# Constant setup on the Pool engine of a raw-Bass latent-attention post-layernorm block: order, waits and semaphore counts, seen with the start-up phase around it

A Trainium2 kernel in raw Bass, reviewed for correctness before it was run.

## The reference

~~~python
import numpy as np
import jax
import jax.numpy as jnp
def _softmax(x, axis=-1):
    return jax.nn.softmax(x, axis=axis)
def _gelu(x):
    return jax.nn.gelu(x, approximate=True)
def _silu(x):
    return jax.nn.silu(x)
def _sigmoid(x):
    return jax.nn.sigmoid(x)
def _layernorm(x, axis=-1, eps=1e-05):
    m = jnp.mean(x, axis=axis, keepdims=True)
    v = jnp.var(x, axis=axis, keepdims=True)
    return (x - m) / jnp.sqrt(v + eps)
def _scatter_add(tgt, idx, src, axis=0):
    return tgt.at[idx].add(src)
def _segment_sum(src, seg, n):
    return jax.ops.segment_sum(src, seg, n)
kernel_name = 'mk_seq_postln_d1_jaxref_r8_20f42c'
def setup_inputs(seed: int=0):
    np.random.seed(seed)
    _w = jnp.asarray
    def _L0_attn_setup():
        import jax, jax.numpy as jnp
        import numpy as np
        import math
        B, T, E = (1, 256, 128)
        H = 16
        D = E // H
        L = 64
        key = jax.random.key(seed)
        ks = jax.random.split(key, 7)
        s = lambda fan: 1.0 / math.sqrt(fan)
        return {'hidden_states': jax.random.normal(ks[0], (B, T, E), dtype=jnp.float32), 'Wq': jax.random.normal(ks[1], (E, E), dtype=jnp.float32) * s(E), 'Wk_down': jax.random.normal(ks[2], (L, E), dtype=jnp.float32) * s(E), 'Wv_down': jax.random.normal(ks[3], (L, E), dtype=jnp.float32) * s(E), 'q_to_latent': jax.random.normal(ks[4], (H, D, L), dtype=jnp.float32) * s(D), 'v_up': jax.random.normal(ks[5], (H, L, D), dtype=jnp.float32) * s(L), 'Wout': jax.random.normal(ks[6], (E, E), dtype=jnp.float32) * s(E)}
    _L0_attn_in = _L0_attn_setup()
    def _L0_ffn_setup():
        import jax, jax.numpy as jnp
        import numpy as np
        FP8_MAX = 448.0
        SCALE = 1.0
        _FP8_DTYPE = getattr(jnp, 'float8_e4m3fn', jnp.float16)
        def quantize_e4m3(t, scale):
            return jnp.clip(t / scale, -FP8_MAX, FP8_MAX).astype(_FP8_DTYPE)
        key = jax.random.key(seed)
        kx, kw = jax.random.split(key)
        B, N, C, F = (8, 512, 128, 128)
        x = jax.random.normal(kx, (B, N, C), dtype=jnp.float32)
        weight = jax.random.normal(kw, (F, C), dtype=jnp.float32) * 0.02
        bias = jnp.zeros((F,), dtype=jnp.float32)
        return {'x': x, 'weight': weight, 'bias': bias}
    _L0_ffn_in = _L0_ffn_setup()
    _d = {'L0_attn_hidden_states': _L0_attn_in['hidden_states'], 'L0_attn_Wq': _L0_attn_in['Wq'], 'L0_attn_Wk_down': _L0_attn_in['Wk_down'], 'L0_attn_Wv_down': _L0_attn_in['Wv_down'], 'L0_attn_q_to_latent': _L0_attn_in['q_to_latent'], 'L0_attn_v_up': _L0_attn_in['v_up'], 'L0_attn_Wout': _L0_attn_in['Wout'], 'L0_ffn_weight': _L0_ffn_in['weight'], 'L0_ffn_bias': _L0_ffn_in['bias']}
    _x0 = _d['L0_attn_hidden_states']
    _d['L0_attn_hidden_states'] = jax.random.normal(jax.random.fold_in(jax.random.key(seed), 1), (1, 2048, 128), dtype=_x0.dtype)
    del _x0
    return _d
def reference(L0_attn_hidden_states, L0_attn_Wq, L0_attn_Wk_down, L0_attn_Wv_down, L0_attn_q_to_latent, L0_attn_v_up, L0_attn_Wout, L0_ffn_weight, L0_ffn_bias):
    def _L0_attn_ref(hidden_states, Wq, Wk_down, Wv_down, q_to_latent, v_up, Wout):
        import jax, jax.numpy as jnp
        import numpy as np
        import math
        B, T, E = (1, 256, 128)
        H = 16
        D = E // H
        L = 64
        b, t, e = hidden_states.shape
        h, d, l = q_to_latent.shape
        Q = (hidden_states @ Wq.T).reshape(b, t, h, d)
        latent_k = hidden_states @ Wk_down.T
        latent_v = hidden_states @ Wv_down.T
        q_lat = jnp.einsum('bthd,hdl->bthl', Q, q_to_latent)
        logits = jnp.einsum('bthl,bsl->bhts', q_lat, latent_k) / math.sqrt(l)
        causal = jnp.tril(jnp.ones((t, t), dtype=bool))
        logits = jnp.where(causal[None, None], logits, jnp.float32(-1e+30))
        attn = jax.nn.softmax(logits, axis=-1)
        ctx_lat = jnp.einsum('bhts,bsl->bhtl', attn, latent_v)
        heads = jnp.einsum('bhtl,hld->bthd', ctx_lat, v_up)
        out = heads.reshape(b, t, h * d) @ Wout.T
        return out
    def _L0_ffn_ref(x, weight, bias):
        import jax, jax.numpy as jnp
        import numpy as np
        FP8_MAX = 448.0
        SCALE = 1.0
        _FP8_DTYPE = getattr(jnp, 'float8_e4m3fn', jnp.float16)
        def quantize_e4m3(t, scale):
            return jnp.clip(t / scale, -FP8_MAX, FP8_MAX).astype(_FP8_DTYPE)
        B, N, C = x.shape
        x2d = x.reshape(B * N, C)
        x_mat = quantize_e4m3(x2d, SCALE).astype(jnp.float16)
        w_mat = quantize_e4m3(weight, SCALE).astype(jnp.float16)
        out2d = (x_mat @ w_mat.T).astype(jnp.float32) * (SCALE * SCALE)
        out2d = out2d + bias
        return out2d.reshape(B, N, -1)
    x = L0_attn_hidden_states
    x = _layernorm(x + _L0_attn_ref(x, L0_attn_Wq, L0_attn_Wk_down, L0_attn_Wv_down, L0_attn_q_to_latent, L0_attn_v_up, L0_attn_Wout), axis=-1)
    x = _layernorm(x + _L0_ffn_ref(x, L0_ffn_weight, L0_ffn_bias), axis=-1)
    return x
_drawn_inputs = setup_inputs
def setup_inputs(seed=0):
    import zlib
    import numpy as np
    out = dict(_drawn_inputs(seed))
    spreads = {'L0_ffn_bias': (0.0, 0.1)}
    factors = {}
    for name, (base, spread) in spreads.items():
        noise = np.random.default_rng([zlib.crc32(name.encode()), seed]).standard_normal(out[name].shape)
        drawn = base * np.exp(spread * noise) if base else spread * noise
        out[name] = jnp.asarray(drawn.astype(out[name].dtype))
    for name, factor in factors.items():
        out[name] = (out[name] * factor).astype(out[name].dtype)
    return out
~~~

## The kernel before

This version failed with a data race:

~~~text
RaceCondition: Serialization hazard (Pool instruction with Q7 core 4 writing SBUF partitions 64-79 then Pool instruction with Q7 core 0 writing SBUF partitions 64-79): the earlier instruction is Pool instruction #12 and engine Pool is only synchronized with Pool instructions through #4 when the current instruction issues; two Q7 cores both reading, or both writing, the same 16 SBUF partitions at the same time can corrupt data and hang the Pool engine (seen on trn2 hardware). Make the Pool engine wait for the earlier instruction's completion before it issues the current one.
Earlier instruction:
I-353 :  PL Memset out=[dt.bfloat16@zero_w_set:[[32, 128], [1, 32]]] mode=Const constant=0  update:S[constants]++1
Current instruction:
I-354 :  PL Memset out=[dt.bfloat16@k_aug_set+393216:[[6144, 32], [1, 6144]]] mode=Const constant=16256  update:S[constants]++1
~~~

~~~python
import concourse.bass as bass
from concourse import mybir
from contextlib import ExitStack
def postln_block_kernel(nc, x, xT, wqT, wk_down, wv_down, q2lT, v_upT, woutT, ffn_wT, ffn_bias, out):
    f32, bf16, f16 = mybir.dt.float32, mybir.dt.bfloat16, mybir.dt.float16
    fp8 = mybir.dt.float8e4
    ALU, ACT, AX = mybir.AluOpType, mybir.ActivationFunctionType, mybir.AxisListType
    T, E = x.shape
    L = wk_down.shape[0]
    H = 16
    D = E // H
    BT = 128
    NB = T // BT
    CW = 512
    NC = T // CW
    BC = CW // BT
    PARTS = 3
    ROWS = PARTS * PARTS * D
    AUG = ROWS + PARTS
    VW = 32
    SCALE = 1.0 / 8.0
    EPS = 1e-5
    assert L == 64 and ROWS == 72
    S_TILES = [(i, c, min(CW, (i + 1) * BT - c * CW)) for i in range(NB) for c in range(i // BC + 1)]
    NS = len(S_TILES)
    GROUPS = [(c, g) for c in range(NC) for g in range(c + 1)]
    NG = len(GROUPS)
    NT = BC * NG
    UNROLL = 3
    S_RING, T_RING, P_RING = 3, 2, 8
    assert NS == NT and NT % P_RING == 0 and (UNROLL * NS) % S_RING == 0 and H % UNROLL == 1
    def offset(c, j):
        return max(0, j - BC * c) * BT
    S_CUTS = [0, 5, 10, 15, 20, 25, 30, 35, 40, 40, 40]
    with ExitStack() as ctx:
        def sb(name, shape, dt=f32):
            return ctx.enter_context(nc.sbuf_tensor(name, shape, dt))
        def sem(name):
            return ctx.enter_context(nc.semaphore(name))
        x_sb = sb("x_sb", [BT, NB, E])
        xT_sb = sb("xT_sb", [E, T])
        wqT_sb = sb("wqT_sb", [E, E])
        wk_sb = sb("wk_sb", [L, E])
        wv_sb = sb("wv_sb", [L, E])
        q2l_sb = sb("q2l_sb", [L, E])
        vup_sb = sb("vup_sb", [L, E])
        wout_sb = sb("wout_sb", [E, E])
        wf_sb = sb("wf_sb", [E, E])
        bias_sb = sb("bias_sb", [BT, E])
        wkh_sb = sb("wkh_sb", [E, E])
        wvh_sb = sb("wvh_sb", [E, E])
        full = sb("full", [E, 2, CW])
        rest = sb("rest", [E, 2, CW])
        q_parts = sb("q_parts", [E, PARTS, T], bf16)
        k_parts = sb("k_parts", [E, PARTS, T], bf16)
        q_aug = sb("q_aug", [AUG, UNROLL, T], bf16)
        k_aug = sb("k_aug", [96, UNROLL, T], bf16)
        v_all = sb("v_all", [BT, NB, E])
        v_head = sb("v_head", [BT, UNROLL, NB, VW])
        probs = sb("probs", [BT, P_RING, CW])
        ctx_sb = sb("ctx_sb", [BT, 2, CW])
        heads = sb("heads", [BT, NB, E])
        tile_max = sb("tile_max", [BT, NB, BC])
        neg_max = sb("neg_max", [BT, NB])
        max_rest = sb("max_rest", [BT, NB])
        max_parts = sb("max_parts", [BT, PARTS, NB], bf16)
        max_rows = sb("max_rows", [PARTS * NB, BT], bf16)
        recip = sb("recip", [BT, NB])
        sel = sb("sel", [BT, D + 1])
        ident_f = sb("ident_f", [BT, BT])
        ident_b = sb("ident_b", [BT, BT], bf16)
        mask = sb("mask", [BT, BT], bf16)
        zero_w = sb("zero_w", [BT, VW], bf16)
        w8 = sb("w8", [E, 2, E], fp8)
        w_t = sb("w_t", [E, 4, E])
        w_q = sb("w_q", [E, E], bf16)
        heads_t = sb("heads_t", [E, 2, CW])
        z = sb("z", [BT, NB, E])
        y = sb("y", [BT, NB, E])
        y8 = sb("y8", [BT, NB, E], fp8)
        y_b = sb("y_b", [BT, NB, E], bf16)
        y_t = sb("y_t", [E, 2, CW], bf16)
        f_h = sb("f_h", [BT, NB, E], f16)
        stats = sb("stats", [BT, 2, NB, 6])
        mv = sb("mv", [BT, 2, NB, 2])
        dev = sb("dev", [BT, 2, NB])
        rstd = sb("rstd", [BT, 2, NB])
        eps = sb("eps", [BT, 1])
        s_bank = [ctx.enter_context(nc.psum_tensor(f"s_bank{n}", [BT, CW], f32)) for n in range(S_RING)]
        t_bank = [ctx.enter_context(nc.psum_tensor(f"t_bank{n}", [BT, CW], f32)) for n in range(T_RING)]
        o_bank = [ctx.enter_context(nc.psum_tensor(f"o_bank{n}", [BT, CW], f32)) for n in range(2)]
        misc = ctx.enter_context(nc.psum_tensor("misc", [BT, CW], f32))
        turned = misc[:, 0:NB * (D + 1)].rearrange("p (b d) -> p b d", d=D + 1)
        max_t = misc[0:PARTS * NB, 256:256 + BT // 2].bitcast(bf16)
        q_dram = nc.dram_tensor("q_parts_dram", [PARTS, E, T], bf16, kind="Internal").ap()
        k_dram = nc.dram_tensor("k_parts_dram", [PARTS, E, T], bf16, kind="Internal").ap()
        x_loaded = sem("x_loaded")
        w_loaded = sem("w_loaded")
        tail_loaded = sem("tail_loaded")
        constants = sem("constants")
        folded = sem("folded")
        folded_sb = sem("folded_sb")
        projected = sem("projected")
        evacuated = sem("evacuated")
        part1 = sem("part1")
        rest_done = sem("rest_done")
        part2 = sem("part2")
        part3 = sem("part3")
        parts_stored = sem("parts_stored")
        def head_sems(name):
            return [sem(f"{name}{b}") for b in range(UNROLL)]
        qk_loaded = head_sems("qk_loaded")
        max_loaded = head_sems("max_loaded")
        s_ready = head_sems("s_ready")
        s_reduced = head_sems("s_reduced")
        max_ready = head_sems("max_ready")
        max_split = head_sems("max_split")
        max_turned = head_sems("max_turned")
        max_copied = head_sems("max_copied")
        t_ready = head_sems("t_ready")
        t_exped = head_sems("t_exped")
        masked = head_sems("masked")
        v_ready = head_sems("v_ready")
        p_used = head_sems("p_used")
        o_copied = head_sems("o_copied")
        ctx_turned = head_sems("ctx_turned")
        normalised = head_sems("normalised")
        HEAD_SEMS = [qk_loaded, max_loaded, s_ready, s_reduced, max_ready, max_split, max_turned, max_copied,
                     t_ready, t_exped, masked, v_ready, p_used, o_copied, ctx_turned, normalised]
        recip_ready = sem("recip_ready")
        t_h = sem("t_h")
        t_hsb = sem("t_hsb")
        t_attn = sem("t_attn")
        t_z = sem("t_z")
        t_stat = sem("t_stat")
        t_mv = sem("t_mv")
        t_dev = sem("t_dev")
        t_rstd = sem("t_rstd")
        t_y = sem("t_y")
        t_y8 = sem("t_y8")
        t_yb = sem("t_yb")
        t_yt = sem("t_yt")
        t_ytsb = sem("t_ytsb")
        t_f = sem("t_f")
        t_fh = sem("t_fh")
        t_w = sem("t_w")
        t_y8b = sem("t_y8b")
        stored = sem("stored")
        CONSTANTS = 12
        QK_LOADS, MAX_LOADS = 16 * PARTS * (PARTS + 1), 16 * PARTS
        block = ctx.enter_context(nc.Block())
        banks = s_bank + t_bank + o_bank
        @block.sync
        def _(sp):
            sp.dma_start(xT_sb[:], xT).then_inc(x_loaded, 16)
            sp.dma_start(wqT_sb[:], wqT).then_inc(w_loaded, 16)
            sp.dma_start(wk_sb[:], wk_down).then_inc(w_loaded, 16)
            sp.dma_start(wv_sb[:], wv_down).then_inc(w_loaded, 16)
            sp.dma_start(q2l_sb[:], q2lT).then_inc(w_loaded, 16)
            sp.dma_start(vup_sb[:], v_upT).then_inc(w_loaded, 16)
            for c in range(NC):
                for n, (src, dst) in enumerate([(q_parts, q_dram), (k_parts, k_dram)]):
                    sp.wait_ge(part3, 2 * c + n + 1)
                    sp.dma_start(dst[:, :, c * CW:(c + 1) * CW].rearrange("p e t -> e p t"),
                                 src[:, :, c * CW:(c + 1) * CW]).then_inc(parts_stored, 16)
            sp.wait_ge(parts_stored, 16 * 2 * NC)
            def load_head(h, b):
                for i in range(PARTS):
                    r = i * PARTS * D
                    sp.dma_start(k_aug[r:r + PARTS * D, b, :],
                                 k_dram[:, bass.ds(h * D, D), :]).then_inc(qk_loaded[b], 16)
                    for j in range(PARTS):
                        sp.dma_start(q_aug[r + j * D:r + j * D + D, b, :],
                                     q_dram[i, bass.ds(h * D, D), :]).then_inc(qk_loaded[b], 16)
            def load_max(b):
                sp.wait_ge(max_copied[b], 1)
                for p in range(PARTS):
                    sp.dma_start(q_aug[ROWS + p:ROWS + p + 1, b, :].rearrange("o (n t) -> o n t", t=BT),
                                 max_rows[p * NB:(p + 1) * NB, :]).then_inc(max_loaded[b], 16)
            sp.wait_ge(constants, CONSTANTS)
            load_head(0, 0)
            load_head(1, 1)
            load_max(0)
            def step(h, b, more):
                nxt, old = (b + 1) % UNROLL, (b + 2) % UNROLL
                if more:
                    sp.wait_ge(o_copied[b], 2)
                    sp.wait_ge(ctx_turned[b], 1)
                    sp.wait_ge(v_ready[nxt], 1)
                    for sems in HEAD_SEMS:
                        sp.sem_clear(sems[old])
                    load_head(h + 2, old)
                load_max(nxt)
            with sp.Fori(0, (H - 1) // UNROLL - 1) as it:
                for k in range(UNROLL):
                    step(it * UNROLL + k, k, True)
            for h in range(H - 1 - UNROLL, H - 1):
                step(h, h % UNROLL, h + 2 < H)
            for g in range(NC):
                sp.wait_ge(stored, 16 * (g + 1))
        @block.gpsimd
        def _(pool):
            pool.dma_start(x_sb[:], x.rearrange("(b p) e -> p b e", p=BT)).then_inc(tail_loaded, 16)
            pool.dma_start(wout_sb[:], woutT).then_inc(tail_loaded, 16)
            pool.dma_start(wf_sb[:], ffn_wT).then_inc(tail_loaded, 16)
            pool.dma_start(bias_sb[:], ffn_bias.rearrange("(o e) -> o e", o=1).broadcast_to([BT, E])).then_inc(tail_loaded, 16)
            done = 0
            def const(ins, wait=None):
                ins.then_inc(constants, 1)
            const(pool.memset(ident_f[:], 0.0))
            const(pool.memset(mask[:], 0.0))
            const(pool.memset(sel[:], 0.0))
            const(pool.memset(zero_w[:], 0.0))
            const(pool.memset(k_aug[64:96, :, :], 1.0))
            const(pool.memset(v_head[:], 0.0))
            const(pool.memset(eps[:], EPS))
            pool.wait_ge(constants, 7)
            const(pool.affine_select(out=ident_f[:], in_=ident_f[:], compare_op=ALU.not_equal, fill=1.0,
                                     base=0, pattern=[[-1, BT]], channel_multiplier=1))
            const(pool.affine_select(out=mask[:], in_=mask[:], compare_op=ALU.is_ge, fill=-1e30,
                                     base=0, pattern=[[-1, BT]], channel_multiplier=1))
            const(pool.memset(v_head[:, :, :, D:D + 1], 1.0))
            pool.wait_ge(constants, 10)
            const(pool.tensor_copy(ident_b[:], ident_f[:]))
            pool.wait_ge(constants, 11)
            sel_src = ident_f[:].rearrange("p (q r) -> p r q", q=4)
            const(pool.memset(zero_w[:], 0.0))
            def copy_values(h, b):
                pool.tensor_copy(v_head[:, b, :, 0:D], v_all[:, :, bass.ds(h * D, D)]).then_inc(v_ready[b], 1)
            def split_max(b, first=False):
                done = max_split[b]
                pool.wait_ge(max_ready[b], 1)
                if not first:
                    pool.wait_ge(max_turned[(b + 2) % UNROLL], 1)
                pool.tensor_copy(max_parts[:, 0, :], neg_max[:]).then_inc(done, 1)
                pool.wait_ge(done, 1)
                pool.tensor_tensor(max_rest[:], neg_max[:], max_parts[:, 0, :], ALU.subtract).then_inc(done, 1)
                pool.wait_ge(done, 2)
                pool.tensor_copy(max_parts[:, 1, :], max_rest[:]).then_inc(done, 1)
                pool.wait_ge(done, 3)
                pool.tensor_tensor(max_parts[:, 2, :], max_rest[:], max_parts[:, 1, :], ALU.subtract).then_inc(done, 1)
            def mask_tiles(b, c):
                for q in range(BC):
                    u = BC * GROUPS.index((c, c)) + q
                    pool.wait_ge(t_exped[b], u + 1)
                    d = probs[:, u % P_RING, q * BT:(q + 1) * BT]
                    pool.affine_select(out=d, in_=d, compare_op=ALU.is_ge, fill=0.0, base=0,
                                       pattern=[[1, BT]], channel_multiplier=-1).then_inc(masked[b], 1)
            split_max(0, first=True)
            pool.wait_ge(evacuated, 2 * NC + NC)
            copy_values(0, 0)
            mask_tiles(0, 0)
            def step(h, b, more):
                nxt, old = (b + 1) % UNROLL, (b + 2) % UNROLL
                if more:
                    pool.wait_ge(p_used[old], NT)
                    copy_values(h + 1, nxt)
                for c in range(1, NC - 1):
                    mask_tiles(b, c)
                if more:
                    split_max(nxt)
                mask_tiles(b, NC - 1)
                if more:
                    mask_tiles(nxt, 0)
            with pool.Fori(0, (H - 1) // UNROLL) as it:
                for k in range(UNROLL):
                    step(it * UNROLL + k, k, True)
            step(H - 1, (H - 1) % UNROLL, False)
        @block.scalar
        def _(act):
            for n in range(2 * NC):
                c, is_k = n // 2, n % 2
                parts, scale = (k_parts, 1.0) if is_k else (q_parts, SCALE)
                act.wait_ge(projected, n + 1)
                if n >= 2:
                    act.wait_ge(part3, n - 1)
                act.activation(full[:, n % 2, :], banks[n % 7][:], ACT.Copy, scale=scale).then_inc(part1, 1)
                act.activation(parts[:, 0, c * CW:(c + 1) * CW], banks[n % 7][:], ACT.Copy,
                               scale=scale).then_inc(evacuated, 1)
            for n in range(2 * NC, 3 * NC):
                act.wait_ge(projected, n + 1)
                c = n - 2 * NC
                act.activation(v_all[:, c * BC:(c + 1) * BC, :].rearrange("p b e -> p (b e)"),
                               banks[n % 7][:], ACT.Copy).then_inc(evacuated, 1)
            def exp_group(b, n, first=False):
                c, g = GROUPS[n]
                for q in range(BC):
                    u = BC * n + q
                    o = offset(c, BC * g + q)
                    act.wait_ge(t_ready[b], u + 1)
                    if u >= P_RING:
                        act.wait_ge(p_used[b], u - P_RING + 1)
                    elif not first:
                        act.wait_ge(p_used[(b + 2) % UNROLL], NT + u - P_RING + 1)
                    act.activation(probs[:, u % P_RING, o:CW], t_bank[u % T_RING][:, o:CW],
                                   ACT.Exp).then_inc(t_exped[b], 1)
            def copy_sums(b, c):
                act.wait_ge(p_used[b], BC * (GROUPS.index((c, c)) + 1))
                if c >= 2:
                    act.wait_ge(ctx_turned[b], c - 1)
                else:
                    act.wait_ge(ctx_turned[(b + 2) % UNROLL], NC + c - 1)
                act.activation(ctx_sb[:, c % 2, :], o_bank[c % 2][:], ACT.Copy).then_inc(o_copied[b], 1)
            exp_group(0, 0, first=True)
            def step(b, more):
                for n in range(NG):
                    c, g = GROUPS[n]
                    if n + 1 < NG:
                        exp_group(b, n + 1)
                    if g == c:
                        copy_sums(b, c)
                if more:
                    exp_group((b + 1) % UNROLL, 0)
            with act.Fori(0, (H - 1) // UNROLL) as it:
                for k in range(UNROLL):
                    step(k, True)
            step((H - 1) % UNROLL, False)
            for g in range(NC):
                act.wait_ge(t_h, g + 1)
                if g >= 2:
                    act.wait_ge(t_attn, g - 1)
                act.activation(heads_t[:, g % 2, :], s_bank[g % 2][:], ACT.Copy).then_inc(t_hsb, 1)
            for g in range(NC):
                act.wait_ge(t_mv, g + 1)
                act.activation(dev[:, 0, g * BC:(g + 1) * BC], mv[:, 0, g * BC:(g + 1) * BC, 1], ACT.Sqrt,
                               bias=eps[:]).then_inc(t_dev, 1)
            for g in range(NC):
                act.wait_ge(t_yt, g + 1)
                if g >= 2:
                    act.wait_ge(t_f, g - 1)
                act.activation(y_t[:, g % 2, :], o_bank[g % 2][:, 0:CW // 2].bitcast(bf16), ACT.Copy).then_inc(t_ytsb, 1)
                act.wait_ge(t_f, g + 1)
                act.activation(f_h[:, g * BC:(g + 1) * BC, :].rearrange("p b e -> p (b e)"),
                               t_bank[g % 2][:], ACT.Copy).then_inc(t_fh, 1)
            for g in range(NC):
                act.wait_ge(t_mv, NC + g + 1)
                act.activation(dev[:, 1, g * BC:(g + 1) * BC], mv[:, 1, g * BC:(g + 1) * BC, 1], ACT.Sqrt,
                               bias=eps[:]).then_inc(t_dev, 1)
            for g in range(NC):
                act.wait_ge(t_y, NC + g + 1)
                act.dma_start(out[g * CW:(g + 1) * CW, :].rearrange("(b p) e -> p b e", p=BT),
                              z[:, g * BC:(g + 1) * BC, :]).then_inc(stored, 16)
        @block.tensor
        def _(pe):
            pe.wait_ge(w_loaded, 16 * 5)
            pe.matmul(misc[:, 0:E], wk_sb[:], q2l_sb[:], start=True, stop=True)
            pe.matmul(misc[:, E:2 * E], wv_sb[:], vup_sb[:], start=True, stop=True).then_inc(folded, 1)
            pe.wait_ge(x_loaded, 16)
            for n in range(3 * NC):
                if n == 1:
                    pe.wait_ge(folded_sb, 1)
                if n >= 7:
                    pe.wait_ge(evacuated, n - 6)
                if n < 2 * NC:
                    c = n // 2
                    w = wkh_sb if n % 2 else wqT_sb
                    mm = pe.matmul(banks[n % 7][:], w[:], xT_sb[:, c * CW:(c + 1) * CW], start=True, stop=True)
                else:
                    c = n - 2 * NC
                    for b in range(BC):
                        t = c * CW + b * BT
                        mm = pe.matmul(banks[n % 7][:, b * BT:(b + 1) * BT], xT_sb[:, t:t + BT], wvh_sb[:],
                                       start=True, stop=True)
                mm.then_inc(projected, 1)
            def max_tile(b, u, ring, first=False):
                i, c, w = S_TILES[u]
                diagonal = c == i // BC
                bank = s_bank[ring]
                if u >= S_RING:
                    pe.wait_ge(s_reduced[b], u - S_RING + 1)
                elif not first:
                    pe.wait_ge(s_reduced[(b + 2) % UNROLL], NS + u - S_RING + 1)
                mm = pe.matmul(bank[:, 0:w], q_aug[0:ROWS, b, i * BT:(i + 1) * BT],
                               k_aug[0:ROWS, b, c * CW:c * CW + w], start=True, stop=not diagonal)
                if diagonal:
                    mm = pe.matmul(bank[:, w - BT:w], ident_b[:], mask[:], start=False, stop=True)
                mm.then_inc(s_ready[b], 1)
            def score_tile(b, n, q, first=False):
                c, g = GROUPS[n]
                j = BC * g + q
                o = offset(c, j)
                u = BC * n + q
                if u >= T_RING:
                    pe.wait_ge(t_exped[b], u - T_RING + 1)
                elif not first:
                    pe.wait_ge(t_exped[(b + 2) % UNROLL], NT + u - T_RING + 1)
                pe.matmul(t_bank[u % T_RING][:, o:CW], k_aug[0:AUG, b, j * BT:(j + 1) * BT],
                          q_aug[0:AUG, b, c * CW + o:(c + 1) * CW], start=True, stop=True).then_inc(t_ready[b], 1)
            def value_group(b, n):
                c, g = GROUPS[n]
                if g == 0 and c >= 2:
                    pe.wait_ge(o_copied[b], c - 1)
                elif g == 0:
                    pe.wait_ge(o_copied[(b + 2) % UNROLL], NC + c - 1)
                if g == 0 and c == 0:
                    for q in range(1, BC):
                        pe.matmul(o_bank[0][q * VW:(q + 1) * VW, :], zero_w[:], q_parts[:, 0, 0:CW],
                                  start=True, stop=False)
                for q in range(BC):
                    j = BC * g + q
                    o = offset(c, j)
                    u = BC * n + q
                    if g == c:
                        pe.wait_ge(masked[b], c * BC + q + 1)
                    else:
                        pe.wait_ge(t_exped[b], u + 1)
                    mm = pe.matmul(o_bank[c % 2][q * VW:(q + 1) * VW, o:CW], v_head[:, b, j, :],
                                   probs[:, u % P_RING, o:CW], start=g == 0 and (c > 0 or q == 0), stop=g == c)
                mm.then_inc(p_used[b], BC)
            def turn_sums(b, c):
                if c == 0:
                    pe.wait_ge(normalised[(b + 2) % UNROLL], 1)
                pe.wait_ge(o_copied[b], c + 1)
                for t in range(BC):
                    mm = pe.matmul(turned[:, c * BC + t, :], ctx_sb[:, c % 2, t * BT:(t + 1) * BT], sel[:],
                                   start=True, stop=True)
                mm.then_inc(ctx_turned[b], 1)
            def turn_max(b):
                pe.wait_ge(max_split[b], 4)
                pe.transpose(max_t, max_parts[:].rearrange("p a b -> p (a b)"), ident_b[:]).then_inc(max_turned[b], 1)
            pe.wait_ge(qk_loaded[0], QK_LOADS)
            for u in range(NS):
                max_tile(0, u, u % S_RING, first=True)
            turn_max(0)
            pe.wait_ge(max_loaded[0], MAX_LOADS)
            for q in range(BC):
                score_tile(0, 0, q, first=True)
            TURN_AFTER = {1: 0, 3: 1, 6: 2}
            def step(b, more):
                nxt = (b + 1) % UNROLL
                pe.wait_ge(v_ready[b], 1)
                if more:
                    pe.wait_ge(qk_loaded[nxt], QK_LOADS)
                for n in range(NG):
                    if n + 1 < NG:
                        for q in range(BC):
                            score_tile(b, n + 1, q)
                            if more:
                                lo, hi = S_CUTS[n], S_CUTS[n + 1]
                                for u in range(lo + (hi - lo) * q // BC, lo + (hi - lo) * (q + 1) // BC):
                                    max_tile(nxt, u, (nxt * NS + u) % S_RING)
                    value_group(b, n)
                    if n in TURN_AFTER:
                        turn_sums(b, TURN_AFTER[n])
                    if n == NG - 2 and more:
                        turn_max(nxt)
                if more:
                    pe.wait_ge(max_loaded[nxt], MAX_LOADS)
                    for q in range(BC):
                        score_tile(nxt, 0, q)
                    pe.wait_ge(max_copied[nxt], 1)
                turn_sums(b, NC - 1)
            with pe.Fori(0, (H - 1) // UNROLL) as it:
                for k in range(UNROLL):
                    step(k, True)
            step((H - 1) % UNROLL, False)
            for g in range(NC):
                pe.wait_ge(normalised[(H - 1) % UNROLL], 1)
                if g >= 2:
                    pe.wait_ge(t_hsb, g - 1)
                for b in range(BC):
                    mm = pe.transpose(s_bank[g % 2][:, b * BT:(b + 1) * BT], heads[:, g * BC + b, :], ident_f[:])
                mm.then_inc(t_h, 1)
                pe.wait_ge(t_hsb, g + 1)
                if g >= 2:
                    pe.wait_ge(t_z, g - 1)
                if g == 0:
                    pe.wait_ge(tail_loaded, 64)
                for b in range(BC):
                    mm = pe.matmul(t_bank[g % 2][:, b * BT:(b + 1) * BT], heads_t[:, g % 2, b * BT:(b + 1) * BT],
                                   wout_sb[:], start=True, stop=True)
                mm.then_inc(t_attn, 1)
            pe.wait_ge(t_w, 11)
            for g in range(NC):
                pe.wait_ge(t_yb, g + 1)
                if g >= 2:
                    pe.wait_ge(t_ytsb, g - 1)
                for b in range(BC):
                    mm = pe.transpose(o_bank[g % 2][:, b * BT // 2:(b + 1) * BT // 2].bitcast(bf16),
                                      y_b[:, g * BC + b, :], ident_b[:])
                mm.then_inc(t_yt, 1)
                pe.wait_ge(t_ytsb, g + 1)
                if g < 2:
                    pe.wait_ge(t_z, NC)
                else:
                    pe.wait_ge(t_fh, g - 1)
                for b in range(BC):
                    mm = pe.matmul(t_bank[g % 2][:, b * BT:(b + 1) * BT], y_t[:, g % 2, b * BT:(b + 1) * BT],
                                   w_q[:], start=True, stop=True)
                mm.then_inc(t_f, 1)
        @block.vector
        def _(dve):
            last = UNROLL - 1
            dve.memset(tile_max[:], -3.0e38).then_inc(p_used[last], NT)
            dve.memset(rstd[:, 0, :], 0.0).then_inc(o_copied[last], NC)
            dve.memset(rstd[:, 1, :], 0.0).then_inc(ctx_turned[last], NC)
            dve.memset(recip[:], 0.0).then_inc(normalised[last], 1)
            dve.wait_ge(constants, 8)
            dve.tensor_reduce(sel[:], ident_f[:].rearrange("p (q r) -> p r q", q=4)[:, 0:D + 1, :], AX.X,
                              ALU.add).then_inc(t_w, 1)
            dve.wait_ge(folded, 1)
            dve.tensor_copy(wkh_sb[:], misc[:, 0:E]).then_inc(t_w, 1)
            dve.wait_ge(t_w, 2)
            dve.tensor_copy(wvh_sb[:], misc[:, E:2 * E]).then_inc(folded_sb, 1)
            for n in range(2 * NC):
                c = n // 2
                parts = k_parts if n % 2 else q_parts
                cs = slice(c * CW, (c + 1) * CW)
                dve.wait_ge(evacuated, n + 1)
                dve.tensor_tensor(rest[:, n % 2, :], full[:, n % 2, :], parts[:, 0, cs],
                                  ALU.subtract).then_inc(rest_done, 1)
                dve.wait_ge(rest_done, n + 1)
                dve.tensor_copy(parts[:, 1, cs], rest[:, n % 2, :]).then_inc(part2, 1)
                dve.wait_ge(part2, n + 1)
                dve.tensor_tensor(parts[:, 2, cs], rest[:, n % 2, :], parts[:, 1, cs],
                                  ALU.subtract).then_inc(part3, 1)
            def reduce_tile(b, u):
                i, c, w = S_TILES[u]
                dve.wait_ge(s_ready[b], u + 1)
                dve.tensor_reduce(tile_max[:, i, c:c + 1], s_bank[(b * NS + u) % S_RING][:, 0:w], AX.X,
                                  ALU.max).then_inc(s_reduced[b], 1)
            def finish_max(b, first=False):
                dve.wait_ge(s_reduced[b], NS)
                dve.tensor_reduce(neg_max[:], tile_max[:], AX.X, ALU.max, negate=True).then_inc(max_ready[b], 1)
                if not first:
                    dve.wait_ge(max_loaded[(b + 2) % UNROLL], MAX_LOADS)
                dve.wait_ge(max_turned[b], 1)
                dve.tensor_copy(max_rows[:], max_t).then_inc(max_copied[b], 1)
            def normalise(h, b):
                dve.wait_ge(ctx_turned[b], NC)
                dve.reciprocal(recip[:], turned[:, :, D]).then_inc(recip_ready, 1)
                dve.wait_ge(recip_ready, 1)
                dve.sem_clear(recip_ready)
                dve.tensor_tensor(heads[:, :, bass.ds(h * D, D)], turned[:, :, 0:D],
                                  recip[:].rearrange("p (b o) -> p b o", o=1).broadcast_to([BT, NB, D]),
                                  ALU.mult).then_inc(normalised[b], 1)
            for u in range(NS):
                reduce_tile(0, u)
            finish_max(0, first=True)
            with dve.Fori(0, (H - 1) // UNROLL) as it:
                for k in range(UNROLL):
                    nxt = (k + 1) % UNROLL
                    for u in range(NS):
                        reduce_tile(nxt, u)
                    finish_max(nxt)
                    normalise(it * UNROLL + k, k)
            normalise(H - 1, (H - 1) % UNROLL)
            t_done = [2]
            def w_step(ins):
                ins.then_inc(t_w, 1)
                t_done[0] += 1
                dve.wait_ge(t_w, t_done[0])
            dve.wait_ge(tail_loaded, 64)
            w_step(dve.tensor_scalar(w_t[:, 0, :], wf_sb[:], 448.0, -448.0, ALU.min, ALU.max))
            w_step(dve.tensor_scalar(w_t[:, 1, :], wf_sb[:], 240.0, -240.0, ALU.min, ALU.max))
            w_step(dve.tensor_scalar(w8[:, 0, :], w_t[:, 1, :], 1.0, None, ALU.mult, saturate=False))
            w_step(dve.tensor_scalar(w8[:, 1, :], w_t[:, 0, :], 0.5, None, ALU.mult, saturate=False))
            w_step(dve.tensor_tensor(w_t[:, 2, :], w_t[:, 0, :], w_t[:, 0, :], ALU.mult))
            w_step(dve.tensor_scalar(w_t[:, 2, :], w_t[:, 2, :], 128.0 ** 2, None, ALU.is_ge))
            w_step(dve.scalar_tensor_tensor(out=w_t[:, 3, :], in0=w8[:, 1, :], scalar=2.0, in1=w8[:, 0, :],
                                            op0=ALU.mult, op1=ALU.subtract))
            w_step(dve.tensor_tensor(w_t[:, 1, :], w_t[:, 3, :], w_t[:, 2, :], ALU.mult))
            dve.tensor_tensor(w_q[:], w_t[:, 1, :], w8[:, 0, :], ALU.add).then_inc(t_w, 1)
            def layernorm(which, g, src, dst):
                base = which * NB + g * BC
                for b in range(g * BC, (g + 1) * BC):
                    dve.bn_stats(stats[:, which, b, :], src[:, b, :]).then_inc(t_stat, 1)
                for b in range(g * BC, (g + 1) * BC):
                    dve.wait_ge(t_stat, which * NB + b + 1)
                    ins = dve.bn_aggr(mv[:, which, b, :], stats[:, which, b, :])
                ins.then_inc(t_mv, 1)
            def normal(which, g, src, dst):
                gs = slice(g * BC, (g + 1) * BC)
                dve.wait_ge(t_dev, which * NC + g + 1)
                dve.reciprocal(rstd[:, which, gs], dev[:, which, gs]).then_inc(t_rstd, 1)
                dve.wait_ge(t_rstd, which * NC + g + 1)
                dve.wait_ge(t_mv, which * NC + g + 1)
                for b in range(g * BC, (g + 1) * BC):
                    ins = dve.tensor_scalar(dst[:, b, :], src[:, b, :], mv[:, which, b, 0:1], rstd[:, which, b:b + 1],
                                            ALU.subtract, ALU.mult)
                ins.then_inc(t_y, 1)
            for g in range(NC):
                gs = slice(g * BC, (g + 1) * BC)
                dve.wait_ge(t_attn, g + 1)
                dve.tensor_tensor(z[:, gs, :].rearrange("p b e -> p (b e)"), t_bank[g % 2][:],
                                  x_sb[:, gs, :].rearrange("p b e -> p (b e)"), ALU.add).then_inc(t_z, 1)
                dve.wait_ge(t_z, g + 1)
                layernorm(0, g, z, y)
            for g in range(NC):
                gs = slice(g * BC, (g + 1) * BC)
                normal(0, g, z, y)
                dve.wait_ge(t_y, g + 1)
                dve.tensor_copy(y8[:, gs, :], y[:, gs, :], saturate=False).then_inc(t_y8, 1)
                dve.wait_ge(t_y8, g + 1)
                dve.tensor_copy(y_b[:, gs, :], y8[:, gs, :]).then_inc(t_yb, 1)
                for b in range(g * BC, (g + 1) * BC):
                    ins = dve.tensor_tensor(y[:, b, :], y[:, b, :], bias_sb[:], ALU.add)
                ins.then_inc(t_y8b, 1)
            for g in range(NC):
                gs = slice(g * BC, (g + 1) * BC)
                dve.wait_ge(t_fh, g + 1)
                dve.wait_ge(t_y8b, g + 1)
                dve.tensor_tensor(y[:, gs, :], y[:, gs, :], f_h[:, gs, :], ALU.add).then_inc(t_z, 1)
                dve.wait_ge(t_z, NC + g + 1)
                layernorm(1, g, y, z)
            for g in range(NC):
                normal(1, g, y, z)
_INS = ["x", "xT", "wqT", "wk_down", "wv_down", "q2lT", "v_upT", "woutT", "ffn_wT", "ffn_bias"]
def kernel(L0_attn_hidden_states, L0_attn_Wq, L0_attn_Wk_down, L0_attn_Wv_down, L0_attn_q_to_latent,
           L0_attn_v_up, L0_attn_Wout, L0_ffn_weight, L0_ffn_bias):
    import numpy as np
    import concourse.bacc as bacc
    from concourse import mybir as _mybir
    from concourse.bass_utils import run_bass_kernel_spmd
    x = np.asarray(L0_attn_hidden_states)[0]
    T, E = x.shape
    H, D, L = L0_attn_q_to_latent.shape
    laid = {
        "x": x,
        "xT": x.T,
        "wqT": np.asarray(L0_attn_Wq).T,
        "wk_down": np.asarray(L0_attn_Wk_down),
        "wv_down": np.asarray(L0_attn_Wv_down),
        "q2lT": np.asarray(L0_attn_q_to_latent).reshape(H * D, L).T,
        "v_upT": np.asarray(L0_attn_v_up).transpose(1, 0, 2).reshape(L, H * D),
        "woutT": np.asarray(L0_attn_Wout).T,
        "ffn_wT": np.asarray(L0_ffn_weight).T,
        "ffn_bias": np.asarray(L0_ffn_bias),
    }
    nc = bacc.Bacc("TRN2", target_bir_lowering=False, num_devices=1)
    arrays, args = {}, []
    for name in _INS:
        a = np.ascontiguousarray(laid[name])
        arrays[f"in_{name}"] = a
        args.append(nc.dram_tensor(f"in_{name}", a.shape, _mybir.dt.from_np(a.dtype), kind="ExternalInput").ap())
    out = nc.dram_tensor("out", (T, E), _mybir.dt.from_np(x.dtype), kind="ExternalOutput").ap()
    postln_block_kernel(nc, *args, out)
    r = run_bass_kernel_spmd(nc, [arrays], core_ids=[0])
    return r.results[0]["out"].reshape(1, T, E)
~~~

## The change

The change rewrites how the Pool engine prepares the identity, mask, zero weights, ones rows, value pads and epsilon. Each instruction now waits for the completion of the one before it, so instructions that map the Q7 cores to different partitions never overlap. The redundant fills of `sel` and `zero_w` are dropped, leaving ten increments of `constants`. The sync engine waits for all ten, and the vector engine waits only for the finished float identity from which it builds `sel`.

~~~diff
--- before.py
+++ after.py
@@ -145,9 +145,9 @@
         t_fh = sem("t_fh")
         t_w = sem("t_w")
         t_y8b = sem("t_y8b")
         stored = sem("stored")
-        CONSTANTS = 12
+        CONSTANTS = 10
         QK_LOADS, MAX_LOADS = 16 * PARTS * (PARTS + 1), 16 * PARTS
         block = ctx.enter_context(nc.Block())
         banks = s_bank + t_bank + o_bank
         @block.sync
@@ -203,29 +203,30 @@
             pool.dma_start(x_sb[:], x.rearrange("(b p) e -> p b e", p=BT)).then_inc(tail_loaded, 16)
             pool.dma_start(wout_sb[:], woutT).then_inc(tail_loaded, 16)
             pool.dma_start(wf_sb[:], ffn_wT).then_inc(tail_loaded, 16)
             pool.dma_start(bias_sb[:], ffn_bias.rearrange("(o e) -> o e", o=1).broadcast_to([BT, E])).then_inc(tail_loaded, 16)
-            done = 0
-            def const(ins, wait=None):
-                ins.then_inc(constants, 1)
-            const(pool.memset(ident_f[:], 0.0))
-            const(pool.memset(mask[:], 0.0))
-            const(pool.memset(sel[:], 0.0))
-            const(pool.memset(zero_w[:], 0.0))
-            const(pool.memset(k_aug[64:96, :, :], 1.0))
-            const(pool.memset(v_head[:], 0.0))
-            const(pool.memset(eps[:], EPS))
+            pool.memset(ident_f[:], 0.0).then_inc(constants, 1)
+            pool.wait_ge(constants, 1)
+            pool.affine_select(out=ident_f[:], in_=ident_f[:], compare_op=ALU.not_equal, fill=1.0,
+                               base=0, pattern=[[-1, BT]], channel_multiplier=1).then_inc(constants, 1)
+            pool.wait_ge(constants, 2)
+            pool.tensor_copy(ident_b[:], ident_f[:]).then_inc(constants, 1)
+            pool.wait_ge(constants, 3)
+            pool.memset(mask[:], 0.0).then_inc(constants, 1)
+            pool.wait_ge(constants, 4)
+            pool.affine_select(out=mask[:], in_=mask[:], compare_op=ALU.is_ge, fill=-1e30,
+                               base=0, pattern=[[-1, BT]], channel_multiplier=1).then_inc(constants, 1)
+            pool.wait_ge(constants, 5)
+            pool.memset(zero_w[:], 0.0).then_inc(constants, 1)
+            pool.wait_ge(constants, 6)
+            pool.memset(k_aug[64:96, :, :], 1.0).then_inc(constants, 1)
             pool.wait_ge(constants, 7)
-            const(pool.affine_select(out=ident_f[:], in_=ident_f[:], compare_op=ALU.not_equal, fill=1.0,
-                                     base=0, pattern=[[-1, BT]], channel_multiplier=1))
-            const(pool.affine_select(out=mask[:], in_=mask[:], compare_op=ALU.is_ge, fill=-1e30,
-                                     base=0, pattern=[[-1, BT]], channel_multiplier=1))
-            const(pool.memset(v_head[:, :, :, D:D + 1], 1.0))
+            pool.memset(v_head[:], 0.0).then_inc(constants, 1)
+            pool.wait_ge(constants, 8)
+            pool.memset(v_head[:, :, :, D:D + 1], 1.0).then_inc(constants, 1)
+            pool.wait_ge(constants, 9)
+            pool.memset(eps[:], EPS).then_inc(constants, 1)
             pool.wait_ge(constants, 10)
-            const(pool.tensor_copy(ident_b[:], ident_f[:]))
-            pool.wait_ge(constants, 11)
-            sel_src = ident_f[:].rearrange("p (q r) -> p r q", q=4)
-            const(pool.memset(zero_w[:], 0.0))
             def copy_values(h, b):
                 pool.tensor_copy(v_head[:, b, :, 0:D], v_all[:, :, bass.ds(h * D, D)]).then_inc(v_ready[b], 1)
             def split_max(b, first=False):
                 done = max_split[b]
@@ -494,9 +495,9 @@
             dve.memset(tile_max[:], -3.0e38).then_inc(p_used[last], NT)
             dve.memset(rstd[:, 0, :], 0.0).then_inc(o_copied[last], NC)
             dve.memset(rstd[:, 1, :], 0.0).then_inc(ctx_turned[last], NC)
             dve.memset(recip[:], 0.0).then_inc(normalised[last], 1)
-            dve.wait_ge(constants, 8)
+            dve.wait_ge(constants, 2)
             dve.tensor_reduce(sel[:], ident_f[:].rearrange("p (q r) -> p r q", q=4)[:, 0:D + 1, :], AX.X,
                               ALU.add).then_inc(t_w, 1)
             dve.wait_ge(folded, 1)
             dve.tensor_copy(wkh_sb[:], misc[:, 0:E]).then_inc(t_w, 1)
~~~

## The check

The check is the build for the chip, then a run in the instruction-level simulator with its race detector on. The run must end, and the outputs must be finite and agree with the reference within bounds. The ways it can end:

A. it passes
B. a data race: two accesses to the same memory (SBUF, PSUM or DRAM) that nothing orders, a PSUM bank conflict among them
C. a semaphore race: a wait that different increments can meet, or an increment or clear that is not ordered with a wait and can change what the wait sees
D. deadlock or hang: instructions wait on each other for ever, whether the build finds the cycle, the simulator stops, or the run times out
E. NaN or inf turns up in an output or on the way
F. wrong values: finite, but they differ from the reference by more than the check allows
G. a read of memory that was never written or still holds another tile's data, or an access out of bounds
H. the build refuses the kernel: no space, an operand or instruction that the hardware rules do not allow, or a check of the builder such as low-precision accumulation
I. the chip stops the program with an error

## The review, before the run

**The Pool setup itself.** Every instruction has `.then_inc(constants, 1)` followed by a `pool.wait_ge`, from 1 to 10. The reported pair, `zero_w` then `k_aug[64:96]`, now has `pool.wait_ge(constants, 6)` between them. The fill after it has `pool.wait_ge(constants, 7)`. This is the completion wait that the earlier report asks for between the two instructions. All later Pool compute instructions span 128 partitions from 0, so each core keeps its own rows.

**Consumers of the constants.**
- DVE's `wait_ge(constants, 2)` follows the `affine_select` that finishes `ident_f`. The reduce writes all nine columns of `sel`, and with the Pool memset of `sel` gone nothing else writes it.
- PE sees `sel` through `folded_sb`, which follows `dve.wait_ge(t_w, 2)`.
- SP waits for `CONSTANTS = 10` before `load_head`, so `qk_loaded[0]` carries `ident_b`, `mask` and the ones rows to PE.
- `t_w` reaches 2 + 8 + 1 = 11, as PE expects.

**Start-up data.** `full` and `rest` are guarded by `part3 >= n - 1`, `rest_done` and `part2`. The DRAM round trip waits for `parts_stored` 128 = 8 DMAs × 16. `QK_LOADS` is 12 × 16 = 192.

**Projection banks: least trust.** Twelve projections rotate over seven banks. n=7 uses `s_bank[0]`, n=8 `s_bank[1]`, n=9 `s_bank[2]`, n=10 `t_bank[0]` and n=11 `t_bank[1]`. PE's own guard is `pe.wait_ge(evacuated, n - 6)`, so its last such wait is `evacuated >= 5`.

PE then waits for `qk_loaded[0]` and runs `max_tile(0, u, u % S_RING, first=True)`, which has no wait for u < 3. What PE knows of ACT at that point:
- `qk_loaded` comes from SP, which waited for `part3 >= 8`.
- `part3` comes from DVE, whose last ACT wait is `evacuated >= 8`. That covers n=7, so `s_bank[0]` is safe.
- SP's other wait, `constants`, comes from Pool, which has not yet waited for ACT.

Tile u=1 writes `s_bank[1][:, 0:256]`, while ACT's copy of n=8 into `v_all` reads all of that bank and raises `evacuated` to 9. No wait on PE's path covers 9. Tile u=2 has the same gap against n=9, which raises it to 10.

`score_tile(0, 0, q, first=True)` repeats the gap on both `t_bank`s for u=0 and u=1. `max_loaded[0]` comes through `split_max(0)`, and Pool's `pool.wait_ge(evacuated, 2 * NC + NC)` stands after that call.

In time, the DRAM round trip probably puts ACT's reads well before these writes. The earlier report, however, argues from what an engine "is only synchronized with", so timing alone does not close the gap. A `pe.wait_ge(evacuated, 3 * NC)` before the first `max_tile` would close it.

**Head semaphores.** SP clears `sems[old]` after `o_copied[b] >= 2`, `ctx_turned[b] >= 1` and `v_ready[nxt] >= 1`. These follow the last waits on the old head: `p_used[old]` by ACT and Pool, `ctx_turned[old]` by ACT, `o_copied[old]` and `normalised[old]` by PE. The next increments follow through `qk_loaded[old]`, or through `max_loaded[nxt]`, which Pool reaches in `mask_tiles(nxt, 0)`. Trips agree: SP 12 + 3 steps, the others 15 plus the last.

**`misc`.** The last `turn_sums` waits for `max_copied[nxt]`, and the next head's first one waits for `normalised`. Sound.

**Final `stored` waits.** Steps of 16 over four output DMAs could be met by mixed increments. This is a small risk and comes at the very end.

**Numerics and space.** Nine bf16 products rebuild the logits. The `zero_w` matmuls fill the columns that the staggered offsets of c=0 skip. SBUF is near 160 KiB a partition and PSUM is exactly eight banks. The old version already built.

Chances: A 9%, B 81%, C 4%, D 2%, E 1%, F 1%, G 1%, H 1%, I 0%.

Forecast: B

## The result

The version failed with a data race.

~~~text
PsumBankConflict: PSUM bank conflict (core 0): PE WRITE(s_bank1) and the earlier Activation READ(s_bank1) both use PSUM bank 1, partitions 0-31, and nothing orders them: the earlier instruction is Activation instruction #17 and engine PE is only synchronized with Activation instructions through #16. Two engines may not access one 2048-byte PSUM bank within the same 32-partition quadrant at the same time, reads included and whether or not their bytes overlap (here partitions 0-127 on Activation and 0-127 on PE): the bank is one single-ported RAM per partition and the hardware does not arbitrate. On trn2 the NEFF runs to completion and NRT reports TRAINIUM_NC_ERROR_TYPE_PSUM_COLLISION (NRT_EXEC_COMPLETED_WITH_ERR, code 1004), a colliding read can return corrupted data and a colliding Activation or DVE write is mostly dropped; measured for every pairing of a PE write, an Activation read or write and a DVE read or write in one block, clean across quadrants and across banks. Order the two with a semaphore wait, or put them on different banks. (neuron-cc's scheduler fences such pairs, in a pass concourse does not run; Tile serializes the accesses to each PSUM bank.)
Prior Instruction I-611 : ACT Activation wait:S[projected]>=9 out=[dt.float32@v_all_set:[[2048, 128], [1, 512]]] in=[dt.float32@s_bank1_set:[[512, 128], [1, 512]], 0, 1, 0] func=ActivationFunctionType.Copy  update:S[evacuated]++1
Current Instruction I-1240 :  PE Matmult out=[dt.float32@s_bank1_set:[[512, 128], [1, 256]]] in=[dt.bfloat16@k_aug_set:[[6144, 72], [1, 256]], dt.bfloat16@q_aug_set+128:[[6144, 72], [1, 128]]] start_tensor_calc=True stop_tensor_calc=False tile_size=(128, 128) tile_position=(0, 0) 
~~~

## The repair

A later version passed the same check. Against the failing version:

~~~diff
--- before.py
+++ after.py
@@ -196,8 +196,7 @@
                     step(it * UNROLL + k, k, True)
             for h in range(H - 1 - UNROLL, H - 1):
                 step(h, h % UNROLL, h + 2 < H)
-            for g in range(NC):
-                sp.wait_ge(stored, 16 * (g + 1))
+            sp.wait_ge(stored, 16 * NC)
         @block.gpsimd
         def _(pool):
             pool.dma_start(x_sb[:], x.rearrange("(b p) e -> p b e", p=BT)).then_inc(tail_loaded, 16)
@@ -419,6 +418,7 @@
             def turn_max(b):
                 pe.wait_ge(max_split[b], 4)
                 pe.transpose(max_t, max_parts[:].rearrange("p a b -> p (a b)"), ident_b[:]).then_inc(max_turned[b], 1)
+            pe.wait_ge(evacuated, 3 * NC)
             pe.wait_ge(qk_loaded[0], QK_LOADS)
             for u in range(NS):
                 max_tile(0, u, u % S_RING, first=True)
~~~

## Which parts matter

Each of these was run through the same check:

- only the part of the repair at lines 199 to 200 (from `for g in range(NC):`) of the failing version: failed with a data race, as before
- only the part of the repair at lines 422 to 422 (from `pe.wait_ge(qk_loaded[0], QK_LOADS)`) of the failing version: failed with a semaphore race ("SemaphoreRace: SP (I-342) waits for semaphore $179 stored >= 16, which can be met by Activation (I-1194) (incremented it to 16) and also by Activation (I-1198) (incremented it to 48): on hardware the wait may pass after either.")

## Why

**The fault.** Nothing on PE's path waits for ACT to finish reading the last four projection banks before PE writes those banks with scores.

The twelve projections rotate through `banks[n % 7]`, where `banks = s_bank + t_bank + o_bank`. So n=8 lands in `s_bank[1]`, n=9 in `s_bank[2]`, n=10 in `t_bank[0]` and n=11 in `t_bank[1]`. PE guards this rotation with `pe.wait_ge(evacuated, n - 6)`, which reaches only `evacuated >= 5` at n=11.

After the projections PE waits on `qk_loaded[0]` and starts `max_tile(0, u, u % S_RING, first=True)`. With `first=True` and u < `S_RING`, neither branch of `max_tile` waits.

**The arithmetic of the message.** ACT issues two activations for each n from 0 to 7, which is 16, then one for each n from 8 to 11. Activation #17, counted from one, is therefore n=8. Its printed wait, `S[projected]>=9`, agrees. It reads all 512 columns of `s_bank1` into `v_all` and raises `evacuated` to 9.

PE's knowledge of ACT stops at #16. `qk_loaded[0]` comes from SP, SP waited for `part3` up to 8, and DVE raised `part3` to 8 after its own wait `evacuated >= 8`. That is the second activation of n=7.

The PE write covers 256 columns, reads `q_aug` at offset 128 and has `stop_tensor_calc=False`. That is `S_TILES[1]`, i=1, c=0, diagonal, in ring slot 1. Tile 0 writes `s_bank[0]`, last read by n=7, so it is covered.

**Where it came from.** The Pool change did not create the gap. The PE and ACT lines are the same in the version before. That run stopped at the Pool report, so the gap was not reported then.

**The repair.** `pe.wait_ge(evacuated, 3 * NC)` before the first `max_tile` is the cure. Only ACT increments `evacuated`, 8 times and then 4, so 12 means that every projection bank has been read. The wait adds real ordering. By the code it also covers n=9 against tile 2, and n=10 and n=11 against the first two score tiles. The run with only this line no longer reports a data race.

**The second fault.** That same run fails with a semaphore race on `stored`. SP waits for 16, 32, 48 and 64, while four output DMAs from ACT all add 16 to one semaphore. The report says that the wait for 16 can be met by either of two of them. `sp.wait_ge(stored, 16 * NC)` leaves one wait, which only the sum of all four DMAs can meet. The old loop also ended with a wait for 64 and did nothing between its waits. So this edit removes ambiguous waits without changing what SP has waited for at the end.

The `stored` edit alone leaves the data race as before. The two parts are independent, and both are needed to pass.

**Not settled.** The message shows that no order exists. It does not show that the two accesses overlapped in simulated time. Whether tile 2 or the score tiles would also be reported was not run separately.

## On a chip

The missing order is a real hazard: the Trainium skill's PSUM page says a matmul write overlapping a ScalarE read of the same bank and quadrant raises `PSUM_COLLISION` and mostly returns wrong data to the reader, here `v_all`. The code puts a DRAM store and reload between n=7 and the first score tile, so ACT has probably finished by then, but no chip run is shown. The `stored` waits look harmless on a chip, because the old loop still ended by waiting for 64.

## The review in hindsight

The review was right, down to the pair of instructions. The deciding step was to list what PE knows of ACT rather than to ask whether a wait stood nearby: "whose last ACT wait is `evacuated >= 8`. That covers n=7", followed by "No wait on PE's path covers 9." It also refused to let the slow DRAM round trip stand in for an order, and the wait it proposed is the one in the repair.

One real flaw is the verdict on `stored`: "This is a small risk and comes at the very end." The mechanism was named correctly, but the check rejects it as soon as the bank race is gone. The code showed this: four `.then_inc(stored, 16)` from one loop of DMAs, with waits for 16, 32 and 48 that nothing ties to a particular DMA. It should have been listed as a second fault hidden behind the first, with the single wait for 64 as its repair. The forecast letter is unaffected, since the data race comes first.

## What to carry to other kernels

When PSUM banks pass from one phase to another, follow the last reader of each bank to the first writer of the next phase, and compare the semaphore value that reader raises with the highest value the writer's waits imply. A guard inside the old rotation does not cover its last turns, and a slow DMA in between is not an order. When a report is cured, the same check may stop at an older fault in lines the change never touched. Check intermediate waits on one semaphore shared by several DMAs in flight: where nothing is done between them, as here, one wait for the full sum can replace them, and where work depends on a particular DMA, a wait for the full sum or a semaphore of that DMA's own serves.
